# A change to a kernel

A Trainium2 kernel in Tile for eight cores. Each change is traced through the code before it is run; then its result is given, and at the end why.

## The inputs

The reference program's inputs, by name, type and shape, before any split over the cores:

~~~text
x: bfloat16 [64, 32, 256]
ctx_512: bfloat16 [64, 257, 128]
L0_xattn_Wq: bfloat16 [256, 1024]
L0_xattn_Wk: bfloat16 [128, 1024]
L0_xattn_Wv: bfloat16 [128, 1024]
L0_xattn_Wo: bfloat16 [1024, 256]
L0_xattn_bo: bfloat16 [256]
L0_attn_Wq: bfloat16 [256, 256]
L0_attn_bq: bfloat16 [256]
L0_attn_Wk: bfloat16 [256, 256]
L0_attn_bk: bfloat16 [256]
L0_attn_Wv: bfloat16 [256, 256]
L0_attn_bv: bfloat16 [256]
L0_attn_Wo: bfloat16 [256, 256]
L0_attn_bo: bfloat16 [256]
L0_attn_nrope_freq: bfloat16 [1]
L0_ffn_Wr: bfloat16 [8, 256]
L0_ffn_br: bfloat16 [8]
L0_ffn_Wl1: bfloat16 [8, 256, 1024]
L0_ffn_bl1: bfloat16 [8, 1024]
L0_ffn_Wl2: bfloat16 [8, 512, 256]
L0_ffn_bl2: bfloat16 [8, 256]
L0_ffn_biases_N: bfloat16 [8]
~~~

## The kernel

This version passes the check below.

~~~python
import math
import concourse.bass as bass
from concourse import mybir
F32 = mybir.dt.float32
BF16 = mybir.dt.bfloat16
U32 = mybir.dt.uint32
I32 = mybir.dt.int32
AF = mybir.ActivationFunctionType
OP = mybir.AluOpType
AX = mybir.AxisListType
NB = 8
NQ = 32
NK = 257
KT = [(0, 86), (86, 86), (172, 85)]
H = 16
NE = 8
def input_shard_spec():
    s8 = ("core_a", "core_b", "hbm")
    return {"x": (s8, None, None), "ctx_512": (s8, None, None)}
def kernel(tc, ins, outs):
    nc = tc.nc
    x_d, ctx_d = ins["x"], ins["ctx_512"]
    out_d = outs[0]
    P = 128
    import contextlib
    with contextlib.ExitStack() as es:
        wp = es.enter_context(tc.tile_pool(name="wp", bufs=1))
        wk = es.enter_context(tc.tile_pool(name="wk", bufs=2))
        ps = es.enter_context(tc.tile_pool(name="ps", bufs=1, space=bass.MemoryType.PSUM))
        def psS(shape, dt=F32, name="psS"):
            return ps.tile(shape, dt, tag="S", bufs=3, name=name)
        def psT(shape, dt=F32, name="psT"):
            return ps.tile(shape, dt, tag="T", bufs=2, name=name)
        def psO(shape, dt=F32, name="psO"):
            return ps.tile(shape, dt, tag="O", bufs=1, name=name)
        def psM(shape, dt=F32, name="psM", c=0):
            return ps.tile(shape, dt, tag=f"M{c}", bufs=1, name=name)
        frq = wp.tile([P, 1], BF16, name="frq")
        x_sb = wp.tile([P, 2, 256], BF16, name="x_sb")
        wk_sb = wp.tile([P, 1024], BF16, name="wk_sb")
        wq_sb = wp.tile([P, 2, 1024], BF16, name="wq_sb")
        ctx_sb = wp.tile([P, NB, 3, 128], BF16, name="ctx_sb")
        wv_sb = wp.tile([P, 1024], BF16, name="wv_sb")
        wo_sb = wp.tile([P, 8, 256], BF16, name="wo_sb")
        w2_sb = wp.tile([P, 2, 768], BF16, name="w2_sb")
        wo2_sb = wp.tile([P, 2, 256], BF16, name="wo2_sb")
        def load_ctx(eng, kt, hf):
            k0, kn = KT[kt]
            eng.dma_start(out=ctx_sb[:kn, 4 * hf:4 * hf + 4, kt, :], in_=ctx_d[4 * hf:4 * hf + 4, k0:k0 + kn, :].rearrange("b p c -> p b c"))
        brow = wp.tile([1, 256 + 768 + 256], BF16, name="brow")
        rrow = wp.tile([1, 2, 2 * NE], BF16, name="rrow")
        nc.vector.memset(rrow[:], 0.0)
        wr_sb = wp.tile([NE, 256], BF16, name="wr_sb")
        bl1_sb = wp.tile([64, 128], BF16, name="bl1_sb")
        bl2_sb = wp.tile([NE, 256], BF16, name="bl2_sb")
        nc.sync.dma_start(out=x_sb[:], in_=x_d[:, :, :].rearrange("b q d -> (b q) d").rearrange("(h p) d -> p h d", p=P))
        nc.scalar.dma_start(out=frq[:], in_=ins["L0_attn_nrope_freq"][:].unsqueeze(0).to_broadcast([P, 1]))
        nc.sync.dma_start(out=wq_sb[:], in_=ins["L0_xattn_Wq"].rearrange("(k p) n -> p k n", p=P))
        nc.scalar.dma_start(out=wk_sb[:], in_=ins["L0_xattn_Wk"][:, :])
        for kt in range(3):
            load_ctx(nc.sync, kt, 0)
        for kt in range(3):
            load_ctx(nc.sync, kt, 1)
        nc.sync.dma_start(out=wv_sb[:], in_=ins["L0_xattn_Wv"][:, :])
        nc.sync.dma_start(out=wo_sb[:], in_=ins["L0_xattn_Wo"].rearrange("(k p) n -> p k n", p=P))
        nc.sync.dma_start(out=brow[:, 0:256], in_=ins["L0_xattn_bo"][:].unsqueeze(0))
        for i, n in enumerate(["Wq", "Wk", "Wv"]):
            nc.sync.dma_start(out=w2_sb[:, :, i * 256:(i + 1) * 256], in_=ins["L0_attn_" + n].rearrange("(k p) n -> p k n", p=P))
        for off, n in [(256, "L0_attn_bq"), (512, "L0_attn_bk"), (768, "L0_attn_bv"), (1024, "L0_attn_bo")]:
            nc.sync.dma_start(out=brow[:, off:off + 256], in_=ins[n][:].unsqueeze(0))
        nc.sync.dma_start(out=wo2_sb[:], in_=ins["L0_attn_Wo"].rearrange("(k p) n -> p k n", p=P))
        nc.sync.dma_start(out=wr_sb[:], in_=ins["L0_ffn_Wr"][:, :])
        nc.sync.dma_start(out=bl1_sb[:], in_=ins["L0_ffn_bl1"].rearrange("e (k p) -> (e k) p", p=P))
        nc.sync.dma_start(out=rrow[:, 1, NE:2 * NE], in_=ins["L0_ffn_biases_N"][:].unsqueeze(0))
        for a in range(2):
            nc.sync.dma_start(out=rrow[:, 0, a * NE:(a + 1) * NE], in_=ins["L0_ffn_br"][:].unsqueeze(0))
        nc.sync.dma_start(out=bl2_sb[:], in_=ins["L0_ffn_bl2"][:, :])
        wl1_sb, wl2_sb = [], []
        for e in range(NE):
            a = wp.tile([P, 2, 1024], BF16, name=f"wl1_{e}")
            nc.sync.dma_start(out=a[:], in_=ins["L0_ffn_Wl1"][e].rearrange("(k p) n -> p k n", p=P))
            wl1_sb.append(a)
            b = wp.tile([P, 4, 256], BF16, name=f"wl2_{e}")
            nc.sync.dma_start(out=b[:], in_=ins["L0_ffn_Wl2"][e].rearrange("(k p) n -> p k n", p=P))
            wl2_sb.append(b)
        nc.scalar.preload_act_table_set("silu_and_others")
        def make_ident(t, n):
            nc.gpsimd.memset(t, 0.0)
            nc.gpsimd.affine_select(out=t, in_=t, compare_op=OP.not_equal, fill=1.0, base=0, pattern=[[-1, n]], channel_multiplier=1)
        warm = wp.tile([P, 512], BF16, name="warm")
        nc.vector.memset(warm[:], 0.0)
        idb = wp.tile([P, P], BF16, name="idb")
        make_ident(idb[:], P)
        mhalf = wp.tile([P, 2], F32, name="mhalf")
        nc.gpsimd.memset(mhalf[:], -0.5)
        iota_p = wp.tile([P, 1], I32, name="iota_p")
        nc.gpsimd.iota(iota_p[:], pattern=[[0, 1]], base=0, channel_multiplier=1)
        io8i = wp.tile([P, 16], I32, name="io8i")
        nc.gpsimd.iota(io8i[:], pattern=[[1, 16]], base=0, channel_multiplier=0)
        ones_r = wp.tile([1, P], BF16, name="ones_r")
        nc.gpsimd.memset(ones_r[:], 1.0)
        idf = wp.tile([P, P], F32, name="idf")
        make_ident(idf[:], P)
        Pts = []
        for i in range(3):
            t = wp.tile([P, 4, NK + 1], BF16, name=f"Pt{i}")
            nc.gpsimd.memset(t[:, :, NK:NK + 1], 0.0)
            Pts.append(t)
        def layernorm(src, out_ap, tagp):
            st = wk.tile([P, 6], F32, tag=tagp + "st", name="st")
            nc.vector.bn_stats(out=st[:], in_=src)
            mv = wk.tile([P, 2], F32, tag=tagp + "mv", name="mv")
            nc.vector.bn_aggr(out=mv[:], in_=st[:])
            ve = wk.tile([P, 1], F32, tag=tagp + "ve", name="ve")
            nc.vector.tensor_scalar(out=ve[:], in0=mv[:, 1:2], scalar1=1e-5, scalar2=None, op0=OP.add)
            rs = wk.tile([P, 1], F32, tag=tagp + "rs", name="rs")
            nc.gpsimd.tensor_tensor(out=rs[:], in0=ve[:], in1=mhalf[:, 0:1], op=OP.pow)
            yield
            nc.vector.tensor_scalar(out=out_ap, in0=src, scalar1=mv[:, 0:1], scalar2=rs[:, 0:1], op0=OP.subtract, op1=OP.mult)
        def mm(out, lhsT, rhs, start=True, stop=True):
            nc.tensor.matmul(out, lhsT, rhs, start=start, stop=stop)
        ENG = mybir.EngineType
        xn1T = wp.tile([P, 2, 2, P], BF16, name="xn1T")
        wkT = wp.tile([P, 8, P], BF16, name="wkT")
        ctxT = wp.tile([P, NB, NK + 1], BF16, name="ctxT")
        qT = wp.tile([P, 2, 8, P], BF16, name="qT")
        QT = wp.tile([P, NB, H, NQ], BF16, name="QT")
        mv1 = wp.tile([P, 2, 2], F32, name="mv1")
        ve1 = wp.tile([P, 2], F32, name="ve1")
        rs1 = wp.tile([P, 2], F32, name="rs1")
        pos_i = wp.tile([P, 1], I32, name="pos_i")
        posf = wp.tile([P, 1], F32, name="posf")
        io16 = wp.tile([P, 16], F32, name="io16")
        nexp = wp.tile([P, 16], F32, name="nexp")
        base_t = wp.tile([P, 1], F32, name="base_t")
        base_b = wp.tile([P, 16], F32, name="base_b")
        ang = wp.tile([P, 16], F32, name="ang")
        acs = wp.tile([P, 16], F32, name="acs")
        sn = wp.tile([P, 16], F32, name="sn")
        cs = wp.tile([P, 16], F32, name="cs")
        ropeC = wp.tile([P, 2, 16], F32, name="ropeC")
        ropeS = wp.tile([P, 2, 16], F32, name="ropeS")
        mask4f = wp.tile([P, 4], F32, name="mask4f")
        mask4 = wp.tile([P, 4, NQ], BF16, name="mask4")
        def ctx_tr(b):
            pt = psT([P, 3, 86], BF16, name="ctxps")
            for kt, (k0, kn) in enumerate(KT):
                nc.tensor.transpose(pt[:, kt, :kn], ctx_sb[:kn, b, kt, :], idb[:kn, :kn])
            nc.vector.tensor_copy(out=ctxT[:, b, 0:NK], in_=pt[:].rearrange("p a b -> p (a b)")[:, 0:NK])
        def xn_tr(hf):
            xn = wk.tile([P, 256], BF16, tag="xn1", name="xn1")
            nc.vector.tensor_scalar(out=xn[:], in0=x_sb[:, hf, :], scalar1=mv1[:, hf, 0:1], scalar2=rs1[:, hf:hf + 1], op0=OP.subtract, op1=OP.mult)
            pt = psM([P, 2, P], BF16, name="xn1ps")
            for k in range(2):
                nc.tensor.transpose(pt[:, k, :], xn[:, k * P:(k + 1) * P], idb[:])
            nc.vector.tensor_copy(out=xn1T[:, :, hf, :], in_=pt[:])
        def q_proj(hf, g):
            pq = psS([P, 4, P], name="pq")
            for i in range(4):
                for k in range(2):
                    mm(pq[:, i, :], wq_sb[:, k, (4 * g + i) * P:(4 * g + i + 1) * P], xn1T[:, k, hf, :], k == 0, k == 1)
            (nc.scalar.copy if g == 0 else nc.vector.tensor_copy)(out=qT[:, hf, 4 * g:4 * g + 4, :], in_=pq[:])
        def qk_proj(hf, g, par):
            pq = psS([P, 4, P], name="pq2")
            for i in range(4):
                mm(pq[:, i, :], wkT[par * 64:(par + 1) * 64, 4 * g + i, :], qT[par * 64:(par + 1) * 64, hf, 4 * g + i, :])
            dst = QT[:, 4 * hf:4 * hf + 4].rearrange("p b (k two) q -> p two k b q", two=2)[:, par, 4 * g:4 * g + 4]
            src = pq[:].rearrange("p i (b q) -> p i b q", q=NQ)
            if par == 0 and (g, hf) != (0, 0):
                nc.scalar.mul(out=dst, in_=src, mul=0.125)
            else:
                nc.vector.tensor_scalar(out=dst, in0=src, scalar1=0.125, scalar2=None, op0=OP.mult)
        def startup():
            wps = psM([P, 512], name="wps")
            for i in range(8):
                mm(wps[:], warm[:, 0:P], warm[:])
            for hf in range(2):
                st = wk.tile([P, 6], F32, tag="st1", name="st1")
                nc.vector.bn_stats(out=st[:], in_=x_sb[:, hf, :])
                nc.vector.bn_aggr(out=mv1[:, hf, :], in_=st[:])
            nc.vector.tensor_scalar(out=ve1[:], in0=mv1[:, :, 1], scalar1=1e-5, scalar2=None, op0=OP.add)
            nc.gpsimd.tensor_tensor(out=rs1[:], in0=ve1[:], in1=mhalf[:], op=OP.pow)
            nc.scalar.activation(out=base_t[:], in_=frq[:], func=AF.Tanh, scale=0.5)
            nc.vector.tensor_copy(out=io16[:], in_=io8i[:])
            nc.vector.tensor_scalar(out=nexp[:], in0=io16[:], scalar1=-1.0 / 16.0, scalar2=None, op0=OP.mult)
            nc.vector.tensor_scalar(out=base_b[:], in0=base_t[:].to_broadcast([P, 16]), scalar1=1700.0, scalar2=10000.0, op0=OP.mult, op1=OP.add)
            nc.gpsimd.tensor_tensor(out=ang[:], in0=base_b[:], in1=nexp[:], op=OP.pow)
            nc.vector.tensor_scalar(out=pos_i[:], in0=iota_p[:], scalar1=31, scalar2=None, op0=OP.bitwise_and)
            nc.vector.tensor_scalar(out=posf[:], in0=pos_i[:], scalar1=2.0 * math.pi / 31.0, scalar2=None, op0=OP.mult)
            xn_tr(0)
            pt = psT([P, 8, P], BF16, name="wkps")
            for k in range(8):
                nc.tensor.transpose(pt[:, k, :], wk_sb[:, k * P:(k + 1) * P], idb[:])
            q_proj(0, 0)
            nc.vector.tensor_copy(out=wkT[:], in_=pt[:])
            nc.vector.tensor_scalar(out=ang[:], in0=ang[:], scalar1=posf[:, 0:1], scalar2=-math.pi, op0=OP.mult, op1=OP.add)
            PI_ = 3.1415925
            nc.vector.tensor_scalar(out=ang[:], in0=ang[:], scalar1=PI_, scalar2=-PI_, op0=OP.min, op1=OP.max)
            nc.vector.tensor_scalar(out=acs[:], in0=ang[:], scalar1=-1.0, scalar2=None, op0=OP.mult)
            nc.vector.tensor_tensor(out=acs[:], in0=acs[:], in1=ang[:], op=OP.min)
            nc.vector.tensor_scalar(out=acs[:], in0=acs[:], scalar1=math.pi / 2, scalar2=None, op0=OP.add)
            nc.scalar.activation(out=sn[:], in_=ang[:], func=AF.Sin)
            nc.scalar.activation(out=cs[:], in_=acs[:], func=AF.Sin)
            nc.scalar.preload_act_table_set("exp_and_others")
            q_proj(0, 1)
            qk_proj(0, 0, 0)
            qk_proj(0, 0, 1)
            ctx_tr(0)
            qk_proj(0, 1, 0)
            qk_proj(0, 1, 1)
            ctx_tr(1)
        def late_consts():
            for i in range(2):
                nc.vector.tensor_scalar(out=ropeC[:, i, :], in0=cs[:], scalar1=-1.0, scalar2=None, op0=OP.mult)
            nc.vector.tensor_copy(out=ropeS[:, 0, :], in_=sn[:])
            nc.vector.tensor_scalar(out=ropeS[:, 1, :], in0=sn[:], scalar1=-1.0, scalar2=None, op0=OP.mult)
            nc.vector.tensor_reduce(out=mask4f[:], in_=idf[:].rearrange("p (b k) -> p b k", k=32), axis=AX.X, op=OP.add)
            nc.gpsimd.tensor_copy(out=mask4[:], in_=mask4f[:].unsqueeze(2).to_broadcast([P, 4, NQ]))
        x3all = wp.tile([P, 2, 8, 256], BF16, name="x3all")
        wrT = wp.tile([P, 2, 2, NE], BF16, name="wrT")
        bl1T = wp.tile([P, 64], F32, name="bl1T")
        def prep_router():
            pt = psM([P, 2, NE], BF16, name="wrps")
            for k in range(2):
                nc.tensor.transpose(pt[:, k, :], wr_sb[:, k * P:(k + 1) * P], idb[:NE, :NE])
            nc.vector.tensor_copy(out=wrT[:], in_=pt[:].unsqueeze(2).to_broadcast([P, 2, 2, NE]))
            pt = psM([P, 64], BF16, name="blps")
            nc.tensor.transpose(pt[:], bl1_sb[:], idb[:64, :64])
            nc.vector.tensor_copy(out=bl1T[:], in_=pt[:])
        ao = [wp.tile([P, 8, P], BF16, name=f"ao{hf}") for hf in range(2)]
        st = {}
        last_exp, pe_exp = [None], [None]
        def stB(b, t):
            hf, bb = divmod(b, 4)
            Pt = Pts[b % 3]
            if t == 0:
                st[b] = (wk.tile([P, 4], F32, tag="nm", bufs=3, name="nm"), wk.tile([P, 4], F32, tag="sm", bufs=3, name="sm"), wk.tile([P, 4], F32, tag="rc", bufs=3, name="rc"))
            nm, sm, rc = st[b]
            s = psS([P, NK], name="s")
            mm(s[:], QT[:, b, 4 * t:4 * t + 4, :].rearrange("p h q -> p (h q)"), ctxT[:, b, 0:NK])
            nc.vector.tensor_reduce(out=nm[:, t:t + 1], in_=s[:], axis=AX.X, op=OP.max, negate=True)
            last_exp[0] = nc.scalar.activation(out=Pt[:, t, 0:NK], in_=s[:], func=AF.Exp, bias=nm[:, t:t + 1], accum_out=sm[:, t:t + 1])
        def stN(b, u, eng=None):
            Pt = Pts[b % 3]
            nm, sm, rc = st[b]
            t = 2 * u
            nc.vector.reciprocal(out=rc[:, t:t + 2], in_=sm[:, t:t + 2])
            if eng is None:
                nc.gpsimd.tensor_tensor(out=Pt[:, t:t + 2, 0:NK], in0=Pt[:, t:t + 2, 0:NK], in1=rc[:, t:t + 2].unsqueeze(2).to_broadcast([P, 2, NK]), op=OP.mult)
            else:
                for w in range(t, t + 2):
                    nc.vector.tensor_scalar(out=Pt[:, w, 0:NK], in0=Pt[:, w, 0:NK], scalar1=rc[:, w:w + 1], scalar2=None, op0=OP.mult)
        def stC(b, u):
            Pt = Pts[b % 3]
            if u == 0:
                st[b, "PT"] = wk.tile([P, 3, 512], BF16, tag="PT", bufs=2, name="PT")
            pt = psT([86, 3, 256], BF16, name="ptps")
            for t in range(2):
                for kt in range(3):
                    nc.tensor.transpose(pt[:, kt, t * P:(t + 1) * P], Pt[:, 2 * u + t, kt * 86:(kt + 1) * 86], idb[:])
            nc.vector.tensor_copy(out=st[b, "PT"][:86, :, u * 256:(u + 1) * 256], in_=pt[:])
        def stO(b):
            PT = st[b, "PT"]
            o = psO([P, H, NQ], name="o")
            for kt, (k0, kn) in enumerate(KT):
                mm(o[:].rearrange("p h q -> p (h q)"), ctx_sb[:kn, b, kt, :], PT[:kn, kt, :], kt == 0, kt == 2)
            OT = wk.tile([P, H, NQ], BF16, tag="OT", bufs=2, name="OT")
            nc.scalar.copy(out=OT[:], in_=o[:])
            st[b, "OT"] = OT
        def stD(b):
            hf, bb = divmod(b, 4)
            OT = st[b, "OT"]
            pv = psO([P, 8, NQ], name="pv")
            for par in range(2):
                for i in range(8):
                    h = 2 * i + par
                    mm(pv[par * 64:(par + 1) * 64, i, :], wv_sb[:, h * 64:(h + 1) * 64], OT[:, h, :])
            nc.scalar.copy(out=ao[hf][:, :, bb * NQ:(bb + 1) * NQ], in_=pv[:])
        def xattn_gen():
            for i in range(10):
                c = i - 1
                d = i - 2
                if i < 8:
                    stB(i, 0)
                if 0 <= c < 8:
                    stN(c, 1, 1 if c == 7 else None)
                if i < 8:
                    stB(i, 1)
                yield
                if d >= 0:
                    stO(d)
                    yield
                if i < 8:
                    stB(i, 2)
                if 0 <= c < 8:
                    stC(c, 0)
                    yield
                if i < 8:
                    stB(i, 3)
                    stN(i, 0)
                yield
                if d >= 0:
                    stD(d)
                    if d == 3:
                        yield "D3"
                if 0 <= c < 8:
                    stC(c, 1)
                if i + 2 < 8:
                    ctx_tr(i + 2)
                yield
            yield "D7"
        def xproj(hf):
            px = psM([P, 256], name="px", c=hf)
            mm(px[:], ones_r[:], brow[:, 0:256], True, False)
            for k in range(8):
                mm(px[:], ao[hf][:, k, :], wo_sb[:, k, :], False, k == 7)
            x1 = wk.tile([P, 256], F32, tag="x1", name="x1")
            nc.vector.tensor_tensor(out=x1[:], in0=px[:], in1=x_sb[:, hf, :], op=OP.add)
            return x1
        def selfattn(hf, x1):
            xn = wk.tile([P, 256], BF16, tag="xn2", name="xn2")
            yield from layernorm(x1[:], xn[:], "l2")
            yield
            pt = psM([P, 2, P], BF16, name="xn2ps", c=hf)
            for k in range(2):
                nc.tensor.transpose(pt[:, k, :], xn[:, k * P:(k + 1) * P], idb[:])
            xT = wk.tile([P, 2, P], BF16, tag="xn2T", name="xn2T")
            nc.scalar.copy(out=xT[:], in_=pt[:])
            yield
            pqk = psM([P, 8, 64], name="pqk", c=hf)
            pqkf = pqk[:].rearrange("p h d -> p (h d)")
            mm(pqkf, ones_r[:], brow[:, 256:768], True, False)
            for k in range(2):
                mm(pqkf, xT[:, k, :], w2_sb[:, k, 0:512], False, k == 1)
            pv = psM([P, 256], name="pv2", c=hf)
            mm(pv[:], ones_r[:], brow[:, 768:1024], True, False)
            for k in range(2):
                mm(pv[:], xT[:, k, :], w2_sb[:, k, 512:768], False, k == 1)
            v = wk.tile([P, 256], BF16, tag="v", name="v")
            nc.scalar.copy(out=v[:], in_=pv[:])
            qk = wk.tile([P, 8, 64], BF16, tag="qk", name="qk")
            nc.scalar.copy(out=qk[:, :, 0:32], in_=pqk[:, :, 0:32])
            t1 = wk.tile([P, 8, 2, 16], F32, tag="t1", name="t1")
            t2 = wk.tile([P, 8, 2, 16], F32, tag="t2", name="t2")
            sp = pqk[:, :, 32:64].rearrange("p h (t j) -> p h t j", t=2)
            nc.vector.tensor_tensor(out=t1[:], in0=sp, in1=ropeC[:].unsqueeze(1).to_broadcast([P, 8, 2, 16]), op=OP.mult)
            nc.vector.tensor_tensor(out=t2[:], in0=sp[:, :, ::-1, :], in1=ropeS[:].unsqueeze(1).to_broadcast([P, 8, 2, 16]), op=OP.mult)
            nc.vector.tensor_tensor(out=qk[:, :, 32:64].rearrange("p h (t j) -> p h t j", t=2), in0=t1[:], in1=t2[:], op=OP.add)
            yield
            pt = psM([64, 8, P], BF16, name="qkps", c=hf)
            for h in range(8):
                nc.tensor.transpose(pt[:, h, :], qk[:, h, :], idb[:])
            qkT = wk.tile([64, 8, P], BF16, tag="qkT", name="qkT")
            nc.vector.tensor_copy(out=qkT[:, 0:5], in_=pt[:, 0:5])
            nc.scalar.copy(out=qkT[:, 5:8], in_=pt[:, 5:8])
            yield
            sc = psM([P, 4, NQ], name="sc", c=hf)
            for b in range(4):
                for h in range(4):
                    mm(sc[b * 32:(b + 1) * 32, h, :], qkT[:, h, b * 32:(b + 1) * 32], qkT[:, 4 + h, b * 32:(b + 1) * 32])
            mx = wk.tile([P, 4], F32, tag="mx", name="mx")
            nc.vector.tensor_reduce(out=mx[:], in_=sc[:], axis=AX.X, op=OP.max)
            sd = wk.tile([P, 4, NQ], F32, tag="sd", name="sd")
            nc.vector.tensor_tensor(out=sd[:], in0=sc[:], in1=mx[:].unsqueeze(2).to_broadcast([P, 4, NQ]), op=OP.subtract)
            yield
            pe = wk.tile([P, 4, NQ], F32, tag="pe", name="pe")
            pe_exp[0] = nc.scalar.activation(out=pe[:], in_=sd[:], func=AF.Exp, scale=0.125)
            yield
            sm = wk.tile([P, 4], F32, tag="sm2", name="sm2")
            nc.vector.tensor_reduce(out=sm[:], in_=pe[:], axis=AX.X, op=OP.add)
            nc.vector.reciprocal(out=sm[:], in_=sm[:])
            at = wk.tile([P, 4, NQ], BF16, tag="at", name="at")
            nc.vector.tensor_tensor(out=at[:], in0=pe[:], in1=sm[:].unsqueeze(2).to_broadcast([P, 4, NQ]), op=OP.mult)
            aT = wk.tile([P, 4, NQ], BF16, tag="aT", name="aT")
            nc.vector.transpose(out=aT[:].rearrange("p h q -> p (h q)"), in_=at[:].rearrange("p h q -> p (h q)"))
            bd = wk.tile([P, 4, 4, NQ], BF16, tag="bd", name="bd")
            nc.vector.tensor_tensor(out=bd[:], in0=aT[:].unsqueeze(2).to_broadcast([P, 4, 4, NQ]), in1=mask4[:].unsqueeze(1).to_broadcast([P, 4, 4, NQ]), op=OP.mult)
            yield
            po = psM([P, 2, P], name="po", c=hf)
            for h in range(4):
                mm(po[(h % 2) * 64:(h % 2) * 64 + 64, h // 2, :], v[:, h * 64:(h + 1) * 64], bd[:, h].rearrange("p b q -> p (b q)"))
            ao = wk.tile([P, 2, P], BF16, tag="ao2", name="ao2")
            nc.scalar.copy(out=ao[:], in_=po[:])
            yield
            px = psM([P, 256], name="px2", c=hf)
            mm(px[:], ones_r[:], brow[:, 1024:1280], True, False)
            for k in range(2):
                mm(px[:], ao[:, k, :], wo2_sb[:, k, :], False, k == 1)
            x2 = wk.tile([P, 256], F32, tag="x2", name="x2")
            nc.vector.tensor_tensor(out=x2[:], in0=px[:], in1=x1[:], op=OP.add)
            return x2
        def router(hf, x2):
            xn = wk.tile([P, 256], F32, tag="xn3", name="xn3")
            yield from layernorm(x2[:], xn[:], "l3")
            yield
            pt = psM([P, 2, P], F32, name="xn3ps", c=hf)
            for k in range(2):
                nc.tensor.transpose(pt[:, k, :], xn[:, k * P:(k + 1) * P], idf[:])
            xTb = xTj[:, :, hf, :]
            nc.scalar.copy(out=xTb, in_=pt[:])
            xTl = wk.tile([P, 2, P], BF16, tag="xn3Tl", name="xn3Tl")
            nc.vector.tensor_tensor(out=xTl[:], in0=pt[:], in1=xTb, op=OP.subtract)
            yield
            pr = psM([P, 2, NE], F32, name="prt", c=hf)
            prf = pr[:].rearrange("p a e -> p (a e)")
            mm(prf, ones_r[:], rrow[:, 0], True, False)
            mm(prf, ones_r[:], rrow[:, 1], False, False)
            for k in range(2):
                mm(prf, xTb[:, k], wrT[:, k].rearrange("p a e -> p (a e)"), False, False)
            for k in range(2):
                mm(prf, xTl[:, k, :], wrT[:, k].rearrange("p a e -> p (a e)"), False, k == 1)
            yield
            t8 = wk.tile([P, 8], F32, tag="t8", name="t8")
            nc.vector.max(out=t8[:], in_=pr[:, 1])
            i8 = wk.tile([P, 8], U32, tag="i8", name="i8")
            nc.vector.max_index(out=i8[:], in_max=t8[:], in_values=pr[:, 1])
            if8 = wk.tile([P, 8], F32, tag="if8", name="if8")
            nc.vector.tensor_copy(out=if8[:], in_=i8[:])
            m2 = wk.tile([P, NE], F32, tag="m2", name="m2")
            nc.vector.tensor_scalar(out=m2[:], in0=io16[:, 0:8], scalar1=if8[:, 1:2], scalar2=None, op0=OP.is_equal)
            df = wk.tile([P, NE], F32, tag="df", name="df")
            nc.vector.scalar_tensor_tensor(out=df[:], in0=io16[:, 0:8], scalar=if8[:, 0:1], in1=m2[:], op0=OP.is_equal, op1=OP.subtract)
            dsx = wk.tile([P, NE], F32, tag="dsx", name="dsx")
            ds = wk.tile([P, 1], F32, tag="ds", name="ds")
            nc.vector.scalar_tensor_tensor(out=dsx[:], in0=df[:], scalar=1.0, in1=pr[:, 0], op0=OP.mult, op1=OP.mult, accum_out=ds[:])
            yield
            th = wk.tile([P, 1], F32, tag="th", name="th")
            nc.scalar.activation(out=th[:], in_=ds[:], func=AF.Tanh, scale=0.5)
            yield
            sm = wk.tile([P, NE], F32, tag="sm3", name="sm3")
            nc.vector.scalar_tensor_tensor(out=sm[:], in0=m2[:], scalar=2.0, in1=df[:], op0=OP.mult, op1=OP.add)
            ew = wk.tile([P, NE], BF16, tag="ew", name="ew")
            nc.vector.scalar_tensor_tensor(out=ew[:], in0=df[:], scalar=th[:, 0:1], in1=sm[:], op0=OP.mult, op1=OP.add)
            yield
            for g in range(2):
                pg = psM([P, 4, P], name="pg", c=hf)
                for i in range(4):
                    mm(pg[:, i, :], ew[:, 4 * g + i:4 * g + i + 1].to_broadcast([P, P]), idb[:])
                nc.scalar.mul(out=G[:, 4 * g:4 * g + 4, hf, :], in_=pg[:], mul=0.5)
            yield
            pw = psM([NE, P], BF16, name="pw", c=hf)
            nc.tensor.transpose(pw[:], ew[:], idb[:])
            ewT = wk.tile([NE, P], BF16, tag="ewT", name="ewT")
            nc.vector.tensor_scalar(out=ewT[:], in0=pw[:], scalar1=0.5, scalar2=None, op0=OP.mult)
            return ewT, x2
        def moe(r0, r1):
            ewT = [r0[0], r1[0]]
            x2 = [r0[1], r1[1]]
            y = []
            for hf in range(2):
                t = (psO if hf == 0 else psM)([P, 256], name=f"y{hf}")
                mm(t[:], ewT[hf][:], bl2_sb[:], True, False)
                y.append(t)
            pend = []
            left = [NE, NE]
            def ymm(e, hfs, us):
                for hf in hfs:
                    left[hf] -= 1
                    for k in range(4):
                        lhs = us[k // 2][:, k % 2, hf - hfs[0]]
                        mm(y[hf][:], lhs, wl2_sb[e][:, k, :], False, left[hf] == 0 and k == 3)
                    if left[hf] == 0:
                        nc.vector.tensor_tensor(out=x3[hf][:], in0=y[hf][:], in1=x2[hf][:], op=OP.add)
                        gather(hf)
            work = [(e, [0, 1]) for e in range(NE - 2)] + [(NE - 2, [0]), (NE - 1, [0]), (NE - 2, [1]), (NE - 1, [1])]
            for wi, (e, hfs) in enumerate(work):
                nh = len(hfs)
                sl = slice(hfs[0], hfs[0] + nh)
                last = wi >= len(work) - 1
                us, pas, pbs, sgs = [], [], [], []
                for g in range(2):
                    pa = psS([P, 2, nh, P], name="pa")
                    for i in range(2):
                        for k in range(2):
                            mm(pa[:, i], wl1_sb[e][:, k, (2 * g + i) * P:(2 * g + i + 1) * P], xTj[:, k, sl, :], k == 0, k == 1)
                    sa = wk.tile([P, 2, nh, P], BF16, tag="sa", bufs=4, name="sa")
                    for i in range(2):
                        c = e * 8 + 2 * g + i
                        nc.scalar.activation(out=sa[:, i], in_=pa[:, i], func=AF.Silu, bias=bl1T[:, c:c + 1])
                    sg = wk.tile([P, 2, nh, P], BF16, tag="sg", bufs=4, name="sg")
                    (nc.vector if last else nc.gpsimd).tensor_tensor(out=sg[:], in0=sa[:], in1=G[:, e, sl, :].unsqueeze(1).to_broadcast([P, 2, nh, P]), op=OP.mult)
                    sgs.append(sg)
                for g in range(2):
                    pb = psT([P, 2, nh, P], name="pb1")
                    for i in range(2):
                        for k in range(2):
                            mm(pb[:, i], wl1_sb[e][:, k, (4 + 2 * g + i) * P:(5 + 2 * g + i) * P], xTj[:, k, sl, :], k == 0, k == 1)
                    u = wk.tile([P, 2, nh, P], BF16, tag="u", bufs=5, name="u")
                    for i in range(2):
                        c = e * 8 + 4 + 2 * g + i
                        nc.vector.scalar_tensor_tensor(out=u[:, i], in0=pb[:, i], scalar=bl1T[:, c:c + 1], in1=sgs[g][:, i], op0=OP.add, op1=OP.mult)
                    us.append(u)
                if pend:
                    ymm(*pend.pop(0))
                pend.append((e, hfs, us))
            while pend:
                ymm(*pend.pop(0))
        xTj = wp.tile([P, 2, 2, P], BF16, name="xTj")
        G = wp.tile([P, NE, 2, P], BF16, name="G")
        x3 = [wp.tile([P, 256], BF16, name=f"x3_{hf}") for hf in range(2)]
        def gather(hf):
            with tc.collective(replica_groups=[list(range(8))], shared_outs=[x3all[:, hf]], sems=1) as cc:
                (recv,) = cc.sems
                cc.remote_dma_broadcast_einops(x3all[:, hf], x3[hf][:], remote_sem=recv, repeat="R p f -> S p R f")
                cc.wait_inc(recv, 16, acquire=[x3all[:, hf]])
            ov = out_d[:, :, :].rearrange("b q d -> (b q) d").rearrange("(r h p) d -> h p r d", h=2, p=P)
            nc.sync.dma_start(out=ov[hf], in_=x3all[:, hf])
        res = {}
        def chain_gen(hf):
            x1 = xproj(hf)
            yield
            x2 = yield from selfattn(hf, x1)
            yield
            res[hf] = yield from router(hf, x2)
        def prep_gen():
            xn_tr(1)
            yield
            for g in range(2):
                q_proj(1, g)
                yield
            for g in range(2):
                for par in range(2):
                    qk_proj(1, g, par)
                    yield
            late_consts()
            yield
            prep_router()
        def merge(main, sides, ratio, until=None):
            cnt = 0
            for tag in main:
                cnt += 1
                if tag is not None:
                    if tag == until:
                        return
                if cnt % ratio == 0 and sides:
                    if next(sides[0], "end") == "end":
                        sides.pop(0)
        def drain(sides):
            while sides:
                for g in list(sides):
                    if next(g, "end") == "end":
                        sides.remove(g)
        with tc.manual_schedule(engines={ENG.PE, ENG.DVE, ENG.Activation, ENG.Pool}):
            startup()
        if True:
            xg = xattn_gen()
            next(xg)
            next(xg)
            sides = [prep_gen()]
            merge(xg, sides, 1, "D7")
            drain(sides)
            chains = [chain_gen(0), chain_gen(1)]
            drain(chains)
            with tc.issue_after(pe_exp[0].ins):
                nc.scalar.preload_act_table_set("silu_and_others")
            moe(res[0], res[1])
~~~

## The check

Each version is built for the chip and then run in the instruction-level simulator with its race detector on. The run must end, and the outputs must be finite and agree with the reference within bounds. A version can fail by a data race, a semaphore race, a deadlock, NaN or inf, wrong values, a read of memory that it has not written, or a refusal by the build. The simulator fills memory that was never written with NaN and refuses most reads of bytes that still belong to an earlier tile. Tile gives a tile its slot at its first write; tiles of one tag take their slots in the order in which the code first writes them, while other ready work may be reordered; a deadlock over slots is found when the kernel is built. The race detector takes semaphore waits and drains, with what follows from them, as order. Queue order serves between TensorE's matmuls and transposes, except in the row-tile case below; on another engine it does not order a compute instruction's write after an earlier compute instruction's read, whatever the distance. It also counts as data races, when nothing orders them, two engines on one PSUM bank and 32-partition quadrant, reads included; two matmuls from different row tiles of one tiling mode into one bank and quadrant; and two Pool instructions in which different Q7 cores both read or both write the same 16 partitions, the cores being counted from each operand's start partition. A wait on an engine's compute instruction covers its earlier compute instructions. Most reads of SBUF or PSUM bytes last written under another tensor's name are refused, padding included.

## Change 1, to the kernel above

~~~diff
--- before.py
+++ after.py
@@ -108,12 +108,16 @@
             Pts.append(t)
         def layernorm(src, out_ap, tagp):
             st = wk.tile([P, 6], F32, tag=tagp + "st", name="st")
+            yield
             nc.vector.bn_stats(out=st[:], in_=src)
             mv = wk.tile([P, 2], F32, tag=tagp + "mv", name="mv")
+            yield
             nc.vector.bn_aggr(out=mv[:], in_=st[:])
             ve = wk.tile([P, 1], F32, tag=tagp + "ve", name="ve")
+            yield
             nc.vector.tensor_scalar(out=ve[:], in0=mv[:, 1:2], scalar1=1e-5, scalar2=None, op0=OP.add)
             rs = wk.tile([P, 1], F32, tag=tagp + "rs", name="rs")
+            yield
             nc.gpsimd.tensor_tensor(out=rs[:], in0=ve[:], in1=mhalf[:, 0:1], op=OP.pow)
             yield
             nc.vector.tensor_scalar(out=out_ap, in0=src, scalar1=mv[:, 0:1], scalar2=rs[:, 0:1], op0=OP.subtract, op1=OP.mult)
@@ -311,136 +315,162 @@
             yield "D7"
         def xproj(hf):
             px = psM([P, 256], name="px", c=hf)
+            yield
             mm(px[:], ones_r[:], brow[:, 0:256], True, False)
             for k in range(8):
                 mm(px[:], ao[hf][:, k, :], wo_sb[:, k, :], False, k == 7)
             x1 = wk.tile([P, 256], F32, tag="x1", name="x1")
+            yield
             nc.vector.tensor_tensor(out=x1[:], in0=px[:], in1=x_sb[:, hf, :], op=OP.add)
             return x1
         def selfattn(hf, x1):
             xn = wk.tile([P, 256], BF16, tag="xn2", name="xn2")
             yield from layernorm(x1[:], xn[:], "l2")
-            yield
             pt = psM([P, 2, P], BF16, name="xn2ps", c=hf)
+            yield
             for k in range(2):
                 nc.tensor.transpose(pt[:, k, :], xn[:, k * P:(k + 1) * P], idb[:])
             xT = wk.tile([P, 2, P], BF16, tag="xn2T", name="xn2T")
+            yield
             nc.scalar.copy(out=xT[:], in_=pt[:])
-            yield
             pqk = psM([P, 8, 64], name="pqk", c=hf)
             pqkf = pqk[:].rearrange("p h d -> p (h d)")
+            yield
             mm(pqkf, ones_r[:], brow[:, 256:768], True, False)
             for k in range(2):
                 mm(pqkf, xT[:, k, :], w2_sb[:, k, 0:512], False, k == 1)
-            pv = psM([P, 256], name="pv2", c=hf)
+            pv = psT([P, 256], name="pv2")
             mm(pv[:], ones_r[:], brow[:, 768:1024], True, False)
             for k in range(2):
                 mm(pv[:], xT[:, k, :], w2_sb[:, k, 512:768], False, k == 1)
             v = wk.tile([P, 256], BF16, tag="v", name="v")
+            yield
             nc.scalar.copy(out=v[:], in_=pv[:])
             qk = wk.tile([P, 8, 64], BF16, tag="qk", name="qk")
+            yield
             nc.scalar.copy(out=qk[:, :, 0:32], in_=pqk[:, :, 0:32])
             t1 = wk.tile([P, 8, 2, 16], F32, tag="t1", name="t1")
             t2 = wk.tile([P, 8, 2, 16], F32, tag="t2", name="t2")
             sp = pqk[:, :, 32:64].rearrange("p h (t j) -> p h t j", t=2)
+            yield
             nc.vector.tensor_tensor(out=t1[:], in0=sp, in1=ropeC[:].unsqueeze(1).to_broadcast([P, 8, 2, 16]), op=OP.mult)
+            yield
             nc.vector.tensor_tensor(out=t2[:], in0=sp[:, :, ::-1, :], in1=ropeS[:].unsqueeze(1).to_broadcast([P, 8, 2, 16]), op=OP.mult)
+            yield
             nc.vector.tensor_tensor(out=qk[:, :, 32:64].rearrange("p h (t j) -> p h t j", t=2), in0=t1[:], in1=t2[:], op=OP.add)
-            yield
             pt = psM([64, 8, P], BF16, name="qkps", c=hf)
+            yield
             for h in range(8):
                 nc.tensor.transpose(pt[:, h, :], qk[:, h, :], idb[:])
             qkT = wk.tile([64, 8, P], BF16, tag="qkT", name="qkT")
+            yield
             nc.vector.tensor_copy(out=qkT[:, 0:5], in_=pt[:, 0:5])
+            yield
             nc.scalar.copy(out=qkT[:, 5:8], in_=pt[:, 5:8])
-            yield
             sc = psM([P, 4, NQ], name="sc", c=hf)
+            yield
             for b in range(4):
                 for h in range(4):
                     mm(sc[b * 32:(b + 1) * 32, h, :], qkT[:, h, b * 32:(b + 1) * 32], qkT[:, 4 + h, b * 32:(b + 1) * 32])
             mx = wk.tile([P, 4], F32, tag="mx", name="mx")
+            yield
             nc.vector.tensor_reduce(out=mx[:], in_=sc[:], axis=AX.X, op=OP.max)
             sd = wk.tile([P, 4, NQ], F32, tag="sd", name="sd")
+            yield
             nc.vector.tensor_tensor(out=sd[:], in0=sc[:], in1=mx[:].unsqueeze(2).to_broadcast([P, 4, NQ]), op=OP.subtract)
-            yield
             pe = wk.tile([P, 4, NQ], F32, tag="pe", name="pe")
+            yield
             pe_exp[0] = nc.scalar.activation(out=pe[:], in_=sd[:], func=AF.Exp, scale=0.125)
-            yield
             sm = wk.tile([P, 4], F32, tag="sm2", name="sm2")
+            yield
             nc.vector.tensor_reduce(out=sm[:], in_=pe[:], axis=AX.X, op=OP.add)
+            yield
             nc.vector.reciprocal(out=sm[:], in_=sm[:])
             at = wk.tile([P, 4, NQ], BF16, tag="at", name="at")
+            yield
             nc.vector.tensor_tensor(out=at[:], in0=pe[:], in1=sm[:].unsqueeze(2).to_broadcast([P, 4, NQ]), op=OP.mult)
             aT = wk.tile([P, 4, NQ], BF16, tag="aT", name="aT")
+            yield
             nc.vector.transpose(out=aT[:].rearrange("p h q -> p (h q)"), in_=at[:].rearrange("p h q -> p (h q)"))
             bd = wk.tile([P, 4, 4, NQ], BF16, tag="bd", name="bd")
+            yield
             nc.vector.tensor_tensor(out=bd[:], in0=aT[:].unsqueeze(2).to_broadcast([P, 4, 4, NQ]), in1=mask4[:].unsqueeze(1).to_broadcast([P, 4, 4, NQ]), op=OP.mult)
-            yield
             po = psM([P, 2, P], name="po", c=hf)
+            yield
             for h in range(4):
                 mm(po[(h % 2) * 64:(h % 2) * 64 + 64, h // 2, :], v[:, h * 64:(h + 1) * 64], bd[:, h].rearrange("p b q -> p (b q)"))
             ao = wk.tile([P, 2, P], BF16, tag="ao2", name="ao2")
+            yield
             nc.scalar.copy(out=ao[:], in_=po[:])
-            yield
             px = psM([P, 256], name="px2", c=hf)
+            yield
             mm(px[:], ones_r[:], brow[:, 1024:1280], True, False)
             for k in range(2):
                 mm(px[:], ao[:, k, :], wo2_sb[:, k, :], False, k == 1)
             x2 = wk.tile([P, 256], F32, tag="x2", name="x2")
+            yield
             nc.vector.tensor_tensor(out=x2[:], in0=px[:], in1=x1[:], op=OP.add)
             return x2
         def router(hf, x2):
             xn = wk.tile([P, 256], F32, tag="xn3", name="xn3")
             yield from layernorm(x2[:], xn[:], "l3")
-            yield
             pt = psM([P, 2, P], F32, name="xn3ps", c=hf)
+            yield
             for k in range(2):
                 nc.tensor.transpose(pt[:, k, :], xn[:, k * P:(k + 1) * P], idf[:])
             xTb = xTj[:, :, hf, :]
+            yield
             nc.scalar.copy(out=xTb, in_=pt[:])
             xTl = wk.tile([P, 2, P], BF16, tag="xn3Tl", name="xn3Tl")
+            yield
             nc.vector.tensor_tensor(out=xTl[:], in0=pt[:], in1=xTb, op=OP.subtract)
-            yield
             pr = psM([P, 2, NE], F32, name="prt", c=hf)
             prf = pr[:].rearrange("p a e -> p (a e)")
+            yield
             mm(prf, ones_r[:], rrow[:, 0], True, False)
             mm(prf, ones_r[:], rrow[:, 1], False, False)
             for k in range(2):
                 mm(prf, xTb[:, k], wrT[:, k].rearrange("p a e -> p (a e)"), False, False)
             for k in range(2):
                 mm(prf, xTl[:, k, :], wrT[:, k].rearrange("p a e -> p (a e)"), False, k == 1)
-            yield
             t8 = wk.tile([P, 8], F32, tag="t8", name="t8")
+            yield
             nc.vector.max(out=t8[:], in_=pr[:, 1])
             i8 = wk.tile([P, 8], U32, tag="i8", name="i8")
+            yield
             nc.vector.max_index(out=i8[:], in_max=t8[:], in_values=pr[:, 1])
             if8 = wk.tile([P, 8], F32, tag="if8", name="if8")
+            yield
             nc.vector.tensor_copy(out=if8[:], in_=i8[:])
             m2 = wk.tile([P, NE], F32, tag="m2", name="m2")
+            yield
             nc.vector.tensor_scalar(out=m2[:], in0=io16[:, 0:8], scalar1=if8[:, 1:2], scalar2=None, op0=OP.is_equal)
             df = wk.tile([P, NE], F32, tag="df", name="df")
+            yield
             nc.vector.scalar_tensor_tensor(out=df[:], in0=io16[:, 0:8], scalar=if8[:, 0:1], in1=m2[:], op0=OP.is_equal, op1=OP.subtract)
             dsx = wk.tile([P, NE], F32, tag="dsx", name="dsx")
             ds = wk.tile([P, 1], F32, tag="ds", name="ds")
+            yield
             nc.vector.scalar_tensor_tensor(out=dsx[:], in0=df[:], scalar=1.0, in1=pr[:, 0], op0=OP.mult, op1=OP.mult, accum_out=ds[:])
-            yield
             th = wk.tile([P, 1], F32, tag="th", name="th")
+            yield
             nc.scalar.activation(out=th[:], in_=ds[:], func=AF.Tanh, scale=0.5)
-            yield
             sm = wk.tile([P, NE], F32, tag="sm3", name="sm3")
+            yield
             nc.vector.scalar_tensor_tensor(out=sm[:], in0=m2[:], scalar=2.0, in1=df[:], op0=OP.mult, op1=OP.add)
             ew = wk.tile([P, NE], BF16, tag="ew", name="ew")
+            yield
             nc.vector.scalar_tensor_tensor(out=ew[:], in0=df[:], scalar=th[:, 0:1], in1=sm[:], op0=OP.mult, op1=OP.add)
             yield
             for g in range(2):
-                pg = psM([P, 4, P], name="pg", c=hf)
+                pg = psS([P, 4, P], name="pg")
                 for i in range(4):
                     mm(pg[:, i, :], ew[:, 4 * g + i:4 * g + i + 1].to_broadcast([P, P]), idb[:])
                 nc.scalar.mul(out=G[:, 4 * g:4 * g + 4, hf, :], in_=pg[:], mul=0.5)
-            yield
-            pw = psM([NE, P], BF16, name="pw", c=hf)
+            pw = psT([NE, P], BF16, name="pw")
             nc.tensor.transpose(pw[:], ew[:], idb[:])
             ewT = wk.tile([NE, P], BF16, tag="ewT", name="ewT")
+            yield
             nc.vector.tensor_scalar(out=ewT[:], in0=pw[:], scalar1=0.5, scalar2=None, op0=OP.mult)
             return ewT, x2
         def moe(r0, r1):
@@ -507,8 +537,7 @@
             nc.sync.dma_start(out=ov[hf], in_=x3all[:, hf])
         res = {}
         def chain_gen(hf):
-            x1 = xproj(hf)
-            yield
+            x1 = yield from xproj(hf)
             x2 = yield from selfattn(hf, x1)
             yield
             res[hf] = yield from router(hf, x2)
@@ -550,7 +579,8 @@
             merge(xg, sides, 1, "D7")
             drain(sides)
             chains = [chain_gen(0), chain_gen(1)]
-            drain(chains)
+            with tc.manual_schedule(engines={ENG.PE, ENG.DVE, ENG.Activation, ENG.Pool}):
+                drain(chains)
             with tc.issue_after(pe_exp[0].ins):
                 nc.scalar.preload_act_table_set("silu_and_others")
             moe(res[0], res[1])
~~~

### Trace

1. The diff, hunk by hunk.
- `layernorm`: four `yield`s added, at tags `l2st`/`l2mv`/`l2ve`/`l2rs` and the `l3` four.
- `xproj`: becomes a generator, with two yields; touches tag M0/M1 and `x1`.
- `selfattn`: yields moved to just before nearly every instruction; `pv2` moves from `psM(c=hf)` to `psT`.
- `router`: the same yields; `pg` moves from `psM` to `psS`; `pw` moves from `psM` to `psT`; the yield before `pw` goes.
- `chain_gen`: `x1 = yield from xproj(hf)`.
- The tail: `drain(chains)` runs inside `tc.manual_schedule` for PE, DVE, Activation and Pool.

2. Does the Python still hand on its values? `xproj` now has `yield`, so a plain call would give a generator. Its only caller is `chain_gen`, which uses `yield from`, and `return x1` reaches `x1`. All new yields give None, and `drain` compares with `"end"`, so no chain is dropped early. Inside `selfattn` the local `ao` does not hide the list that `xproj` reads, since they are separate scopes. `res[0]` and `res[1]` are set before `moe`.

3. Emission order. `drain` takes one step of chain 0, then the same step of chain 1. Both chains have identical yield counts, so they stay in lockstep to the end. First trip: nothing is emitted, because `px` is only named. Second: the 9 matmuls of `px` for hf 0, then those for hf 1. Middle: `pqk` and `pv` of hf 0 are emitted in one step, then those of hf 1. Last: the `ewT` scaling of hf 0, then of hf 1.

4. Can a fixed order over four engines lock on PSUM slots? It is enough that emission order is itself executable: at each first write, enough older tiles of that tag have all their accessors emitted already.
- M0, chain 0: `px` (read by the `x1` add), `xn2ps` (read by the `xT` copy), `pqk` (read by the scalar copy, `t1`, `t2`), `qkps` (two copies), `sc` (`mx`, `sd`), `po` (copy), `px2` (add), `xn3ps` (copy and `xTl`), `prt` (max, max_index, `dsx`).
Each reader stands above the next tile's first write in the same chain, so one buffer suffices. M1 is the same list for chain 1. Older M0 users, `wps`, `xn1ps`, `wrps` and `blps`, have their readers emitted before `drain(chains)`.

5. `pqk` deserves a second look: it is still unread when `pv` is written. In the old code `pv2` shared M with `pqk` while `pqk` had later readers emitted after it, namely `nc.scalar.copy(out=qk[:, :, 0:32], ...)` and `t1`, `t2`. With one buffer that would need those readers to be issued ahead of `pv`'s matmuls; a free scheduler can do so, but in a fixed order the Activation queue would meet `v`'s copy of `pv` first, while `pv` waits for `pqk`. The new line `pv = psT([P, 256], name="pv2")` removes exactly that cycle.

6. Tag T, two buffers. After the last `ptps` come `pv2` hf 0, `pv2` hf 1, `pw` hf 0, `pw` hf 1, then `pb1`. Both `pv2` fit; `pw` hf 0 needs `pv2` hf 0 released, and its sole reader, the copy to `v`, is emitted far earlier. `pw` hf 1 likewise needs `pv2` hf 1. The `pb1` tiles of `moe` need `pw` read, and those `ewT` instructions are emitted before `moe`.

7. Tag S, three buffers: `pg` four times, each written by four matmuls and read by `nc.scalar.mul` in the same step. The fourth (hf 1, g 1) reuses the slot of the first, whose reader is three readers earlier in the Activation order. The `pa` tiles come after. No cycle.

8. SBUF tags of `wk` with bufs=2. Each chain tag (`xn2`, `x1`, `x2`, `qk`, `t1`, `pe`, `sm2`, `sm3`, `ew` and the rest) has one tile per chain, two in all, so no chain tile waits for another. `x1` lives until the `x2` add and `x2` until `moe`; neither is reused. Names requested before a yield are harmless, as the slot comes at the first write.

9. Could the manual order hold up xattn work? `px` of hf 1 waits for `ao[1]`, hence for `stD(7)`. Those instructions are emitted earlier and depend on nothing in the chains; no xattn tile uses M1, and T, S and O tiles of xattn precede the chain ones in tag order. PE sits longer, but nothing circular forms.

10. Bank rules for the moved tiles. `pv2` is 256 fp32, 1 KiB; `pg` is 512 fp32, a full bank; `pw` is 8 partitions by 128 bf16. All fit one bank. `pv2` opens with start True, which by the Trainium skill's PSUM page clears the bits of the bank and quadrants; nothing else shares that bank. The four `pg` groups each end in one matmul, so clearing hurts no open sum. `pw` is a bf16 transpose with 128 columns, so its pairs are aligned words. Each read covers only written bytes.

11. Two engines on one bank: `pqk` is read by Activation and DVE, and `qkps` by DVE for heads 0–4 and Activation for 5–7. The yields sit between them, but does manual order lose the ordering? The pages of Tile put dependency tracking in the per-instruction hook, before scheduling, and say that Tile serializes any same-bank pair of two engines within a tensor, so each such pair still gets an edge. The edges follow emission order, which agrees with the manual queues.

12. Row tiles: `pv2`'s K=1 matmul against `brow` is followed by K=128 ones in one bank, the shape `pqk` also has. Both begin at row 0, so they overlap in row groups rather than lying in different row tiles. `sc` has K=64, all from partition 0. `pg` and `pw` have K=128.

13. The activation tables. `pe_exp[0]` ends as hf 1's exp, which lockstep places after hf 0's. The `silu_and_others` preload follows it by `issue_after`, and may land before or after the two `Tanh` instructions. `startup` runs `Tanh` after preloading that same set, and the Trainium skill's ScalarE page lists tanh in the exp set, so either place serves. No `Exp` remains afterwards.

14. Arithmetic: no operand, scale or operand order is altered by any hunk; only placement and order are. Engine legality is also unaltered: Pool still touches only SBUF (`ve`, `mhalf`, `rs`).

15. Weighing. The largest danger was a slot cycle under the fixed order, and the riskiest new access is `pv`'s first write beside a live `pqk`; `psT([P, 256], name="pv2")` closes it, with two buffers for two chains. Remaining doubt lies in how the builder joins a manual region to the free work around it, which the printed lines do not show in detail. The forecast is a pass; a deadlock would be the next most likely result.

Verdict before the run: it passes the check (chance of passing: 88 in 100).

### Result

The version passed the check.

## Why change 1 passed

A near version deadlocked:

~~~text
concourse.bass_interp.DeadlockException: Deadlock detected!
Tile pv2_1007 (needed by I-1008, InstMatmult from kernel.py::125) is waiting for a slot of tag 'M0' of pool 'ps' (bufs=1); all of that tag's slots are held by pqk_1001.
If the tiles on a line above must be live at the same time, raise bufs= for their tag or give some of them another tag.
Core 0, ins I-1009, InstMatmult from kernel.py::125 deadlocked waiting for instruction I-1008, InstMatmult from kernel.py::125 to start in instruction I-1009
Core 0, ins I-1010, InstMatmult from kernel.py::125 deadlocked waiting for instruction I-1009, InstMatmult from kernel.py::125 to start in instruction I-1010
[cut]
~~~

From that version to this one:

~~~diff
--- before.py
+++ after.py
@@ -340,5 +340,5 @@
             for k in range(2):
                 mm(pqkf, xT[:, k, :], w2_sb[:, k, 0:512], False, k == 1)
-            pv = psM([P, 256], name="pv2", c=hf)
+            pv = psT([P, 256], name="pv2")
             mm(pv[:], ones_r[:], brow[:, 768:1024], True, False)
             for k in range(2):
@@ -464,9 +464,9 @@
             yield
             for g in range(2):
-                pg = psM([P, 4, P], name="pg", c=hf)
+                pg = psS([P, 4, P], name="pg")
                 for i in range(4):
                     mm(pg[:, i, :], ew[:, 4 * g + i:4 * g + i + 1].to_broadcast([P, P]), idb[:])
                 nc.scalar.mul(out=G[:, 4 * g:4 * g + 4, hf, :], in_=pg[:], mul=0.5)
-            pw = psM([NE, P], BF16, name="pw", c=hf)
+            pw = psT([NE, P], BF16, name="pw")
             nc.tensor.transpose(pw[:], ew[:], idb[:])
             ewT = wk.tile([NE, P], BF16, tag="ewT", name="ewT")
~~~

The place that could most easily have broken is `pv` inside `drain(chains)` under `tc.manual_schedule`. `pqk` is written, then `pv` is written in the same step, and only afterwards come `pqk`'s readers: `qk[:, :, 0:32]`, `t1` and `t2`. Activation's fixed order puts the copy of `pv` into `v` ahead of its copy of `pqk`.

The near version drew `pv` with `psM(..., c=hf)`, tag M0 with bufs=1. Its message says `pv2_1007` waits for a slot of `M0`, held by `pqk_1001`. `pqk` is released only after its readers, and its Activation reader stands behind the copy of `pv`: a cycle. The rule, one slot given out only when the older tile's accessors are done, rests on the code and the message.

`pv = psT([P, 256], name="pv2")` breaks it: tag T has two buffers, for one `pv2` per chain, and older T tiles have their readers emitted earlier. In the starting kernel the same `psM` line passed because the chains were not under `manual_schedule`, so `pqk`'s readers could likely be issued before `pv`'s matmuls.

`pg` and `pw` also moved; read by the code, each M predecessor's readers are already emitted, so leaving them in M would likely not lock (not run alone).

The trace in hindsight. The forecast was right. Step 5 decided it, and it named the near version's cycle, `pv` on M against an unread `pqk`. Step 3's "identical yield counts" holds, and its trips, "First trip: nothing is emitted" and so on, check out too. Step 7, "whose reader is three readers earlier in the Activation order", holds: four `nc.scalar.mul`, the first and fourth three apart. Step 13 leans on the page's table listing tanh with exp and on the content of `silu_and_others`, which the `Tanh` in `startup` only suggests. Step 11 rests on Tile's bank tracking for its edges. Step 4 speaks of readers of `wps`, which has none: its only accessors are the eight matmuls in `startup`. The pass settles step 15's doubt about joining the manual region to free work, for this build in the simulator; nothing about the chip.

To carry over. When code is moved under a fixed issue order, check each one-buffer PSUM tag: every reader of the old tile must be emitted, on its engine's queue, before anything that depends on the next tile of that tag.
